# A change to a kernel

A Trainium2 kernel in raw Bass. Each change is traced through the code before it is run; then its result is given, and at the end why.

## The inputs

The reference program's inputs, by name, type and shape:

~~~text
x: float32 [6250, 64]
src: int32 [200000]
dst: int32 [200000]
edge_attr_64: float32 [200000, 64]
L0_gnn_Wl1: float32 [64, 64]
L0_gnn_bl1: float32 [64]
L0_gnn_Wr1: float32 [64, 64]
L0_gnn_br1: float32 [64]
L0_gnn_We1: float32 [64, 64]
L0_gnn_att1: float32 [64]
L0_gnn_bo1: float32 [64]
L0_gnn_Wl2: float32 [64, 64]
L0_gnn_bl2: float32 [64]
L0_gnn_Wr2: float32 [64, 64]
L0_gnn_br2: float32 [64]
L0_gnn_We2: float32 [64, 64]
L0_gnn_att2: float32 [64]
L0_gnn_bo2: float32 [64]
L0_gnn_Wskip: float32 [64, 64]
L0_gnn_bskip: float32 [64]
L1_gnn_eps: float32 []
L1_gnn_W1: float32 [64, 64]
L1_gnn_b1: float32 [64]
L1_gnn_W2: float32 [64, 64]
L1_gnn_b2: float32 [64]
L1_gnn_gamma: float32 [64]
L1_gnn_beta: float32 [64]
L2_gnn_qk_w: float32 [64, 64]
L2_gnn_qk_b: float32 [64]
L2_gnn_v_w: float32 [64, 64]
L2_gnn_v_b: float32 [64]
L2_gnn_o_w: float32 [64, 64]
L2_gnn_o_b: float32 [64]
L2_gnn_ln_g: float32 [64]
L2_gnn_ln_b: float32 [64]
L3_gnn_W1: float32 [64, 128]
L3_gnn_b1: float32 [128]
L3_gnn_W2: float32 [128, 64]
L3_gnn_b2: float32 [64]
~~~

## The kernel

This version passes the check below. Parts that the changes do not touch are left out, as marked.

~~~python
import concourse.bass as bass
from concourse import mybir
from contextlib import ExitStack
import numpy as np
F32 = mybir.dt.float32
BF16 = mybir.dt.bfloat16
I32 = mybir.dt.int32
I16 = mybir.dt.int16
ALU = mybir.AluOpType
ACT = mybir.ActivationFunctionType
AX = mybir.AxisListType
P = 128
N = 6250
D = 64
E = 200000
NT = -(-N // P)
NP = NT * P
GE = 512
# ... lines 19 to 21 left out
NGC = -(-NG // P)
NGP = NGC * P
TG = 4
RING = 8
DRAIN = 4
TURN = 4
HB = 2 * NT
HALF = P // 2
# ... lines 30 to 42 left out
ODD = TAIL - WOVEN * RING
NWC = -(-NW // P)
# ... lines 45 to 48 left out
FREE = 16
# ... lines 50 to 54 left out
class Kit:
# ... lines 56 to 58 left out
    def sb(self, name, shape, dt=F32, ctx=None):
        return (ctx or self.ctx).enter_context(self.nc.sbuf_tensor(name, shape, dt))
    def ps(self, name, shape, dt=F32, ctx=None):
        return (ctx or self.ctx).enter_context(self.nc.psum_tensor(name, shape, dt))
    def sem(self, name):
        self.sems.append(self.held.enter_context(self.nc.semaphore(name)))
        return self.sems[-1]
def clear_gone(pool, k):
    for sem in k.gone_sems:
# ... lines 68 to 91 left out
def layer_norm(nc, k, tag, src, dst, tmp, st, relu_in=False, relu_out=False, add_to=None, filled=0):
    s_in, s_off, s_sq, s_var, s_sd = (k.sem(tag + x) for x in ("_in", "_off", "_sq", "_var", "_sd"))
# ... lines 94 to 96 left out
    with ExitStack() as own:
        bank = k.ps(tag + "_bank", [P, 512], F32, own)
# ... lines 99 to 147 left out
def linear(nc, k, tag, h, w_d, width, out, ident, ring=None, rows_d=None, src_d=None, code_d=None):
    s_w, s_one = k.sem(tag + "_w"), k.sem(tag + "_one")
    s_turned, s_ht, s_made, s_out = (k.sem(tag + x) for x in ("_turned", "_ht", "_made", "_out"))
    groups = tile_groups()
    last = len(groups) - 1
# ... lines 153 to 215 left out
        sb = lambda n, s, d=F32: k.sb("adj_" + n, s, d, ctx)
        self.low = sb("low", [P, NCH + SPARE])
# ... lines 218 to 224 left out
        self.tiles = sb("tiles", [P, 2, NT, WT, WD], BF16)
class Ring:
    def __init__(self, k, tag, ctx):
        self.rows = k.sb(tag + "_rows", [P, RING, GC, D + 1], F32, ctx)
        self.idx = k.sb(tag + "_idx", [P, RING, GC], I32, ctx)
        sem = lambda n: k.ctx.enter_context(k.nc.semaphore(f"{tag}_{n}"))
# ... lines 231 to 235 left out
def store_rows(sp, ring, rows_d, xlr, s_evacuated):
    for a, z in PIECES:
        sp.wait_ge(s_evacuated, z)
        at = slice(a * TG, min(z * TG, NT))
# ... lines 240 to 244 left out
    return sp.snap(group, min_val=0, max_val=NG - 1)
def first_indices(sp, tag, words, ring, src_d):
    pair, group = sp.alloc_register(tag + "_first_pair"), sp.alloc_register(tag + "_first_group")
# ... lines 248 to 266 left out
def prologue(nc, k, ins, x, h, square, stats, vec, eps_sb, identb, iota_node, turns_sb, dst16_d, code_d, scr_d, mm_d, plan, xlr,
             ring, rows_d, xr_d):
    ident, ones = k.ident, k.ones
# ... lines 270 to 274 left out
    s_16, s_out, s_code, s_code_turned, s_code_i = (
        k.sem("pro_" + n) for n in ("dst16", "stored", "code", "code_turned", "code_int"))
    s_off, s_sq, s_var, s_sd, s_h = (k.sem("pro_" + n) for n in ("off", "squared", "var", "sd", "normed"))
    s_one, s_turned, s_ht, s_made, s_evac = (k.sem("pro_" + n) for n in ("one_row", "turned", "ht", "made", "evacuated"))
# ... lines 279 to 288 left out
    low, key, winbase, iota_lo, iota_key, wtab = (plan.low, plan.key, plan.winbase, plan.iota_lo, plan.iota_key,
# ... lines 290 to 293 left out
    with ExitStack() as own:
        sb = lambda n, sh, d=F32: k.sb("pro_" + n, sh, d, own)
# ... lines 296 to 301 left out
        whole = sb("whole", [P, 2, NGC])
# ... lines 303 to 329 left out
        first = sb("first", [P, NWC])
        last = sb("last", [P, NWC])
# ... lines 332 to 339 left out
        def load_chunks(sp):
            rows = ins["dst_row"].rearrange("(c e) -> c e", e=P)
# ... lines 342 to 344 left out
        def load_groups(sp):
            rows = ins["dst_row"].rearrange("(g e) -> g e", e=GE)
# ... lines 347 to 659 left out
def gat_edges(nc, k, tag, ea_d, src_d, dst16_d, code_d, rows_d, xr_d, we_d, att_d, acc, top, ident,
# ... lines 661 to 668 left out
    s_g, s_id, rows, idx = ring.s_g, ring.s_id, ring.rows, ring.idx
    s_hot = [k.sem(f"{tag}_hot_{x}") for x in ("first", "even", "odd")]
    s_used = [k.sem(f"{tag}_used_{x}") for x in ("first", "even", "odd")]
# ... lines 672 to 684 left out
    with ExitStack() as own:
        sb = lambda n, sh, d=F32: k.sb(f"{tag}_{n}", sh, d, own)
# ... lines 687 to 706 left out
        sps = [k.ps(f"{tag}_sps{j}", [P, 512], F32, own) for j in range(2)]
# ... lines 708 to 712 left out
        def _(sp):
# ... lines 714 to 717 left out
            group = sp.alloc_register(tag + "_group")
            pair = sp.alloc_register(tag + "_sp_pair")
# ... lines 720 to 732 left out
            def range_parts(u):
# ... lines 734 to 739 left out
                blocks = [sp.snap(half[0], min_val=0, max_val=HB), sp.snap(half[1], min_val=1, max_val=HB - 1)]
# ... lines 741 to 806 left out
        def _(dve):
            dve.sem_inc(s["sum"], FREE + 3)
# ... lines 809 to 843 left out
            pair = dve.alloc_register(tag + "_dve_pair")
# ... lines 845 to 866 left out
            def turn(i, woven):
                tiles = [dve.snap(r, min_val=0, max_val=IDLE) for r in carry]
                for u in range(TURN):
# ... lines 870 to 877 left out
                    near = dstb[:, bass.ds((i & 1) * TURN + u, 1), :].rearrange("p a e -> p (a e)") if woven else dstb[:, ODD + u, :]
# ... lines 879 to 943 left out
        def _(act):
            for n in ("fifth", "weight", "evac"):
                act.sem_inc(s[n], FREE)
            if second:
                for level in range(3):
                    for j, (a, z) in enumerate(PARTS):
# ... lines 950 to 952 left out
                        act.activation(part, rest[:, a:z, :] if level else xlr[:, a:z, D:2 * D], ACT.Copy).then_inc(s_part, 1)
# ... lines 954 to 963 left out
            act.sem_inc(s_empty, 2)
            act.sem_inc(s_stored, 16)
            def visit(step, u, drained=False):
# ... lines 967 to 971 left out
                act.activation(shrink[:, (u - 2) % 4:(u - 2) % 4 + 1], oldtop[:, (u - 2) % 4:(u - 2) % 4 + 1], ACT.Exp,
                               bias=newtop[:, j:j + 1], scale=-1.0)
                act.drain().then_inc(s["weight"], 1)
                if not drained:
                    j = u % 2
                    act.wait_ge(s["message"], count("message", step, 0))
                    act.wait_ge(s["score"], count("score", step, 2))
                    act.activation(relu[:, j, :], mps[j][:, 0:GE // 2], ACT.Copy, scale=0.2).then_inc(s["fifth"], 1)
                j = (u - 2) % 2
                act.wait_ge(s["turned"], count("turned", step, 2))
                act.wait_ge(s["sum"], count("sum", step, 4))
                act.activation(wtsT[:, j, :], tps[:], ACT.Copy).then_inc(s["evac"], 1)
            def empty(step, u, slot, part):
                act.wait_ge(s_window, step + 1)
                to = plan.tiles[:, bass.ds(slot, 1), :, part, :]
                act.activation(to.rearrange("p a h d -> p (a h) d"),
                               counts[u % 2][:, 0:WD * NT].rearrange("p (d h) -> p h d", h=NT), ACT.Copy).then_inc(s_empty, 1)
# ... lines 989 to 1004 left out
            def rest_and_drain(first_step, slot, first_part, parts):
# ... lines 1006 to 1020 left out
            with act.Fori(0, half - second) as i:
                slot = act.snap(i & 1, min_val=0, max_val=1)
# ... lines 1023 to 1034 left out
        def _(pe):
            pe.wait_ge(s_w, 32)
            for n in ("score", "turned"):
                pe.sem_inc(s[n], FREE)
            pe.sem_inc(s_set, 1)
            pe.wait_ge(s_set, 3)
            tails = pe.value_load(turns_sb[0:1, 0:1], min_val=1, max_val=(VTAB - TAIL) // TURN)
            for sem in s_used:
                pe.sem_inc(sem, 1)
# ... lines 1044 to 1046 left out
            def count_edges(step, bank):
# ... lines 1048 to 1060 left out
                pe.matmul(bank[:, 0:WD * NT], none[:, 0:P], none[:], start=False, stop=True).then_inc(s_window, 1)
            def turn(i, woven, first=False):
                visits(i * RING, RING, i, woven, first)
            def visits(first_step, many, filled, woven, first=False, back=None, slot=0):
                for u in range(many):
# ... lines 1066 to 1083 left out
                    pe.wait_ge(s["weight"], count("weight", step, 2))
                    pe.wait_ge(s["evac"], count("evac", step, 3))
# ... lines 1086 to 1090 left out
                    if not (first and u < 3):
                        pe.wait_ge(s["evac"], count("evac", step, 3))
# ... lines 1093 to 1097 left out
                        last.then_inc(s["sum"], 1)
# ... lines 1099 to 1104 left out
                    last.then_inc(s["score"], 1)
# ... lines 1106 to 1113 left out
            with pe.Fori(0, tails) as i:
                visits(i * TURN + TAIL, TURN, i + WOVEN, False, back=pe.snap(behind, min_val=ODD - 3, max_val=RING - 3),
                       slot=ODD)
                pe.reg_mov(behind, RING - 3)
            for u in range(DRAIN):
                step = tails * TURN + (TAIL + u)
                if u == 0:
# ... lines 1121 to 1126 left out
                    last.then_inc(s["score"], 1)
                if u < 2:
                    j = (u - 2) % 2
                    pe.wait_ge(s["weight"], count("weight", step, 2))
                    pe.wait_ge(s["evac"], count("evac", step, 3))
# ... lines 1132 to 1134 left out
                if u < 3:
                    j, v = (u - 3) % 2, ODD + (TURN + u - 3)
                    pe.wait_ge(s["evac"], count("evac", step, 3))
# ... lines 1138 to 1141 left out
                    last.then_inc(s["sum"], 1)
                count_edges(TAIL + u, counts[u % 2])
@phase
def gat_merge(nc, k, tag, acc, top, filled=0):
    s_diff, s_exp = k.sem(tag + "_merge_diff"), k.sem(tag + "_merge_exp")
    k.sems.append(k.adjacency_stored[0])
    with ExitStack() as own:
        odd = k.sb(tag + "_odd_top", [P, NT], F32, own)
# ... lines 1150 to 1153 left out
        scale = lambda p, j, a: fall[p, j, a:NT].unsqueeze(2).to_broadcast([p.stop - p.start, NT - a, D + 1])
        low, high, every = slice(0, HALF), slice(HALF, P), slice(0, P)
        bank = k.ps(tag + "_bank", [P, 512], F32, own)
# ... lines 1157 to 1164 left out
        def _(dve):
# ... lines 1166 to 1175 left out
            dve.wait_ge(s_exp, 1)
# ... lines 1177 to 1183 left out
        def _(act):
            act.wait_ge(s_diff, 1)
            act.activation(fall[:], fall[:], ACT.Exp).then_inc(s_exp, 1)
        if filled:
            @block.tensor
            def _(pe):
                pe.wait_ge(s_exp, 1)
                fill(pe, k, bank, filled)
def gat_mean(nc, k, acc, out, bias_sb, st, add=None):
    with nc.Block() as block:
        @block.vector
        def _(dve):
            whole = acc[:].rearrange("p (t b) f -> p t b f", b=2)[:, :, 0, :]
# ... lines 1197 to 1207 left out
def propagate(nc, k, tag, adj_d, src, parts, out, deg, scale=None, eps_sb=None, bias=None, out_d=None):
    HOLD = 4
    s_in = [k.sem(f"{tag}_in{j}") for j in range(HOLD)]
    s_scaled, s_part, s_rest, s_mm, s_st, s_out = (
        k.sem(tag + x) for x in ("_scaled", "_part", "_rest", "_mm", "_staged", "_out"))
    s_stored = k.sem(tag + "_stored")
    W = 3 * D + 1
# ... lines 1215 to 1217 left out
    with ExitStack() as own:
        adj = k.sb(tag + "_adj", [P, HOLD, NT * P], BF16, own)
# ... lines 1220 to 1228 left out
        def _(sp):
            def tile(t, b):
                sp.wait_ge(s_mm, t + 1)
                sp.dma_start(adj[:, b, :], adj_d[bass.ds(t, 1), :, :].rearrange("a p f -> (a p) f")).then_inc(s_in[b], 16)
# ... lines 1233 to 1237 left out
            if out_d is not None:
                for a, z in ((0, most), (most, full)):
                    sp.wait_ge(s_out, z + 2)
                    sp.dma_start(out_d[a * P:z * P, :].rearrange("(t p) f -> p t f", p=P), out[:, a:z, :]).then_inc(s_stored, 16)
                sp.wait_ge(s_out, NT + 2)
# ... lines 1243 to 1245 left out
        def _(pe):
            pe.sem_inc(s_mm, HOLD)
            pe.wait_ge(s_part, 5)
            def tile(t, turn, b):
                pe.wait_ge(s_st, t + 1)
                pe.wait_ge(s_in[b], turn * 16 + 16)
# ... lines 1252 to 1264 left out
        def _(act):
            act.sem_inc(s_st, 2)
# ... lines 1267 to 1274 left out
            def tile(t, b):
                act.wait_ge(s_mm, t + (HOLD + 1))
                act.wait_ge(s_out, t + 1)
                act.activation(stage[:, b % 2, :], banks[b % 2][:, 0:W], ACT.Copy).then_inc(s_st, 1)
# ... lines 1279 to 1284 left out
        def _(dve):
# ... lines 1286 to 1295 left out
            dve.sem_inc(s_out, 2)
# ... lines 1297 to 1302 left out
            def tile(t, b):
# ... lines 1304 to 1312 left out
                if eps_sb is not None:
                    dve.scalar_tensor_tensor(of_tile(out), of_tile(src), eps_sb[:, 0:1], tmp[:, b, :], ALU.mult, ALU.add
                                             ).then_inc(s_out, 1)
# ... lines 1316 to 1318 left out
                if bias is not None:
                    dve.scalar_tensor_tensor(of_tile(out), tmp[:, b, :], scale[:, bass.ds(t, 1)], of_tile(out), ALU.mult, ALU.add
                                             ).then_inc(s_out, 1)
                else:
                    dve.tensor_scalar(of_tile(out), tmp[:, b, :], scale[:, bass.ds(t, 1)], None, ALU.mult).then_inc(s_out, 1)
# ... lines 1324 to 1329 left out
def mlp(nc, k, tag, h, wa_d, hid, wb_d, bias_row, out, ident):
    s_w, s_one, s_turned, s_ht, s_first, s_hidden, s_made, s_out = (k.sem(tag + x) for x in (
# ... lines 1332 to 1334 left out
    last = len(groups) - 1
    with ExitStack() as own:
# ... lines 1337 to 1341 left out
        hidden = [k.ps(f"{tag}_hp{j}", [P, TG * P], F32, own) for j in range(2)]
        made = [k.ps(f"{tag}_mp{j}", [P, 512], F32, own) for j in range(2)]
# ... lines 1344 to 1352 left out
        def _(pe):
# ... lines 1354 to 1360 left out
            def first(g):
# ... lines 1362 to 1367 left out
            def second(g):
                a, z = groups[g]
                pe.wait_ge(s_hidden, g + 1)
                if g >= 2:
                    pe.wait_ge(s_out, g - 1)
# ... lines 1373 to 1380 left out
            for g in range(1, last + 3):
                if g <= last:
                    turn(g)
                if 1 <= g <= last + 1:
                    first(g - 1)
# ... lines 1386 to 1388 left out
        def _(act):
            for g, (a, z) in enumerate(groups):
# ... lines 1391 to 1394 left out
                act.activation(h2[0:hid, g % 2, 0:n], hidden[g % 2][0:hid, 0:n], ACT.Relu).then_inc(s_hidden, 1)
        @block.vector
        def _(dve):
# ... lines 1398 to 1401 left out
            def give(g):
                a, z = groups[g]
                dve.wait_ge(s_made, g + 1)
                dve.tensor_copy(out[:, a:z, 0:D], made[g % 2][:, 0:(z - a) * D].rearrange("p (t f) -> p t f", f=D)
                                ).then_inc(s_out, 1)
# ... lines 1407 to 1417 left out
def batch_norm(nc, k, z, h, x, ones, gb_d):
    s_g, s_sq, s_mm, s_var, s_sd, s_row, s_bp = (k.sem("bn_" + n) for n in
                                                 ("gb", "sq", "sums", "var", "sd", "row", "bcast"))
    s_off, s_squared, s_both = (k.sem("bn_" + n) for n in ("off", "squared", "both"))
    lastp = N - (NT - 1) * P
    with ExitStack() as own:
        sb = lambda n, s: k.sb("bn_" + n, s, F32, own)
        sq = sb("sq", [P, NT, D])
        both = sb("both", [P, NT, D])
        sums = sb("sums", [P, 2, D])
# ... lines 1428 to 1431 left out
        tot = k.ps("bn_tot", [P, 512], F32, own)
        bp = k.ps("bn_bp", [P, 512], F32, own)
# ... lines 1434 to 1439 left out
        def _(dve):
            dve.memset(sums[:], 0.0)
            dve.drain()
            dve.tensor_reduce(sums[:, 0, :], z[:, 0:NT - 1, :].rearrange("p t f -> p f t"), AX.X, ALU.add)
            dve.drain()
            dve.tensor_tensor(sums[0:lastp, 0, :], sums[0:lastp, 0, :], z[0:lastp, NT - 1, :], ALU.add)
# ... lines 1446 to 1453 left out
            dve.tensor_reduce(sums[:, 1, :], sq[:, 0:NT - 1, :].rearrange("p t f -> p f t"), AX.X, ALU.add)
            dve.drain()
            dve.tensor_tensor(sums[0:lastp, 1, :], sums[0:lastp, 1, :], sq[0:lastp, NT - 1, :], ALU.add)
# ... lines 1457 to 1476 left out
        def _(pe):
            for j in range(2):
                pe.wait_ge(s_sq, j + 1)
                pe.matmul(tot[:, 64 * j:64 * j + D], ones[:], sums[:, j, :], start=True, stop=True).then_inc(s_mm, 1)
            pe.wait_ge(s_row, 1)
            pe.matmul(bp[:, 0:2 * D], ones[0:1, :], row[:].rearrange("o a f -> o (a f)"), start=True, stop=True).then_inc(s_bp, 1)
# ... lines 1483 to 1494 left out
def keys_and_values(nc, k, h, w_d, keys, values, ident):
    s_w, s_one, s_turned, s_ht, s_keys, s_vals, s_kout, s_vout = (
        k.sem("kv_" + x) for x in ("w", "one", "turned", "ht", "keys", "values", "keys_out", "values_out"))
    groups = tile_groups()
    last = len(groups) - 1
    with ExitStack() as own:
# ... lines 1501 to 1503 left out
        turned = [k.ps(f"kv_tp{j}", [P, TG * P], F32, own) for j in range(2)]
        kp = [k.ps(f"kv_kp{j}", [P, TG * P], F32, own) for j in range(2)]
        vp = [k.ps(f"kv_vp{j}", [P, 512], F32, own) for j in range(2)]
# ... lines 1507 to 1516 left out
        def _(pe):
# ... lines 1518 to 1524 left out
            def apply(g):
# ... lines 1526 to 1528 left out
                if g >= 2:
                    pe.wait_ge(s_kout, g - 1)
                    pe.wait_ge(s_vout, g - 1)
                    pe.nop(nofuse=True)
# ... lines 1533 to 1537 left out
                op.then_inc(s_vals, 1)
            turn(0)
            fill(pe, k, kp[1], 10)
            pe.wait_ge(s_w, 48)
            pe.wait_ge(s_one, 1)
            for g in range(1, last + 1):
                turn(g)
                apply(g - 1)
            apply(last)
        @block.scalar
        def _(act):
            for g, (a, z) in enumerate(groups):
                act.wait_ge(s_turned, g + 1)
                if g >= 2:
                    act.wait_ge(s_vals, g - 1)
                n = (z - a) * P
                act.activation(ht[0:D, g % 2, 0:n], turned[g % 2][0:D, 0:n], ACT.Copy).then_inc(s_ht, 1)
        @block.vector
        def _(dve):
            dve.memset(ht[D:D + 1, :, :], 1.0).then_inc(s_one, 1)
            for g, (a, z) in enumerate(groups):
                n = (z - a) * P
                dve.wait_ge(s_keys, g + 1)
                dve.tensor_copy(keys[:, a:z, :].rearrange("p t n -> p (t n)"), kp[g % 2][:, 0:n]).then_inc(s_kout, 1)
                dve.wait_ge(s_vals, g + 1)
                dve.tensor_copy(values[:, a:z, :].rearrange("p t f -> p (t f)"), vp[g % 2][:, 0:(z - a) * D]
                                ).then_inc(s_vout, 1)
@phase
def attention(nc, k, adj_d, keys, values, out, ident, ones):
# ... lines 1567 to 1635 stand in the diff
            with sp.Fori(0, GROUPS // 2 - 1) as i:
                ask_next(i * 2 + 2, 0)
# ... lines 1638 to 1761 stand in the diff
            dve.tensor_reduce(pick[:], ident[:].rearrange("p (a b) -> p a b", b=32)[:, :, 0], AX.X, ALU.add)
            dve.memset(five[:], 5.0)
# ... lines 1764 to 1796 stand in the diff
                dve.drain()
                dve.reciprocal(den[:, 1, 0:tiles], den[:, 0, 0:tiles])
# ... lines 1799 to 1823 stand in the diff
        @block.vector
        def _(dve):
            if scale is not None:
                dve.tensor_tensor(y[:], y[:], scale[:].unsqueeze(1).to_broadcast([P, NT, D]), ALU.mult)
                dve.drain()
                dve.tensor_tensor(y[:], y[:], shift[:].unsqueeze(1).to_broadcast([P, NT, D]), ALU.add)
                dve.drain()
            dve.tensor_tensor(x[:], x[:], y[:], ALU.add)
@phase
def degree_scale(nc, k, deg, dinv):
    s_d, s_r = k.sem("deg_plus"), k.sem("deg_root")
    with nc.Block() as block:
        @block.gpsimd
        def _(pool):
            clear_gone(pool, k)
        @block.vector
        def _(dve):
            dve.tensor_scalar(deg[:, 0:NT], deg[:, 0:NT], 1.0, None, ALU.add).then_inc(s_d, 1)
            dve.wait_ge(s_r, 1)
            dve.reciprocal(dinv[:, 0:NT], dinv[:, 0:NT])
        @block.scalar
        def _(act):
            act.wait_ge(s_d, 1)
            act.activation(dinv[:, 0:NT], deg[:, 0:NT], ACT.Sqrt).then_inc(s_r, 1)
STAGE = "full"
def build(nc, ins, out_d, stage):
    ctx = ExitStack()
    with ctx:
        k = Kit(nc, ctx)
        dram = lambda n, s, d: nc.dram_tensor(n, s, d).ap()
# ... lines 1854 to 1859 left out
        adj_d = dram("adj_scr", (NT, P, NT * P), BF16)
# ... lines 1861 to 1864 left out
        ones = k.sb("ones", [P, P])
# ... lines 1866 to 1871 left out
        k.ones, k.ident = ones, ident
# ... lines 1873 to 1875 left out
        with ExitStack() as lay:
            plan = Counting(k, lay)
            g = node("g_sb", lay)
            for n in (1, 2):
                tag = f"gat{n}"
                with ExitStack() as edges:
# ... lines 1882 to 1890 left out
                    gat_edges(nc, k, tag, ins["ea"], ins["src_g"], dst16_d.rearrange("(g e) -> g e", e=GE), code_d,
                              rows_d, xr_d, ins[f"we{n}"], ins[f"att{n}"], acc, top, ident, iota_node, turns, plan, adj_d, n - 1,
# ... lines 1893 to 1915 left out
        with ExitStack() as own:
            parts = node("gin_parts", own, 3 * D + 1, BF16)
            propagate(nc, k, "gin_sum", adj_d, h, parts, z, deg, eps_sb=eps_sb)
        mlp(nc, k, "gin_mlp", z, ins["gin_w1"], D, ins["gin_w2"], 1, z, ident)
        batch_norm(nc, k, z, h, x, ones, ins["gin_gb"])
# ... lines 1921 to 1924 left out
        with ExitStack() as own:
            keys = k.sb("keys", [P, NT, P], F32, own)
            values = node("values", own)
            keys_and_values(nc, k, h, ins["w_qkv"], keys, values, ident)
            attention(nc, k, adj_d, keys, values, z, ident, ones)
            linear(nc, k, "o_lin", z, ins["w_o"], D, values, ident)
            add_pair(nc, k, z, values, h)
# ... lines 1932 to 1939 left out
        propagate(nc, k, "gcn1_sum", adj_d, h, parts, z, None, scale=dinv)
        mlp(nc, k, "gcn_mlp", z, ins["gcn_w1"], P, ins["gcn_w2"], 0, h, ident)
        propagate(nc, k, "gcn2_sum", adj_d, h, parts, x, None, scale=dinv, bias=vec["gcn_b2"], out_d=out_d)
# ... lines 1943 to 1999 left out
def kernel(**inputs):
# ... lines 2001 to 2004 left out
    ins = {n: nc.dram_tensor(f"in_{n}", v.shape, mybir.dt.from_np(v.dtype), kind="ExternalInput").ap()
# ... lines 2006 to 2010 left out
~~~

## The check

Each version is built for the chip and then run in the instruction-level simulator with its race detector on. The run must end, and the outputs must be finite and agree with the reference within bounds. A version can fail by a data race, a semaphore race, a deadlock, NaN or inf, wrong values, a read of memory that it has not written, or a refusal by the build. The simulator fills memory that was never written with NaN and refuses most reads of bytes that still belong to an earlier tile. The race detector takes semaphore waits and drains, with what follows from them, as order. Queue order serves between TensorE's matmuls and transposes, except in the row-tile case below; on another engine it does not order a compute instruction's write after an earlier compute instruction's read, whatever the distance. It also counts as data races, when nothing orders them, two engines on one PSUM bank and 32-partition quadrant, reads included; two matmuls from different row tiles of one tiling mode into one bank and quadrant; and two Pool instructions in which different Q7 cores both read or both write the same 16 partitions, the cores being counted from each operand's start partition. A wait on an engine's compute instruction covers its earlier compute instructions. Most reads of SBUF or PSUM bytes last written under another tensor's name are refused, padding included.

## Change 1, to the kernel above

~~~diff
--- before.py
+++ after.py
@@ -1567,69 +1567,84 @@
     GT = 4
     GROUPS = NT // GT
     LAST = NT - GROUPS * GT
-    PIECE = 7
-    NPC = NT // PIECE
-    SLOTS_IN = 4
-    Q = 4
-    quads = [(a, min(a + Q, NT)) for a in range(0, NT, Q)]
-    NQD = len(quads)
+    W = GT * P
+    U = 2 * W
     END = NT - 1
+    UNITS = END // 2
+    FEW = END // (2 * GT)
+    PIECE = 8
+    NPC = END // PIECE
+    ES, WS, TS = 4, 6, 4
+    LAG = 4
     AHEAD = 64
-    PAIRS = NT // 2
-    LOWS = END // Q * (Q - 1)
     LOW, HIGH = float(np.exp(-5.0)), float(np.exp(5.0))
     s_set, s_ask = k.sem("at_set"), [k.sem(f"at_ask{j}") for j in range(2)]
-    s_in = [k.sem(f"at_in{j}") for j in range(SLOTS_IN)]
-    s_low, s_late, s_sum = k.sem("at_low"), k.sem("at_late"), k.sem("at_sum")
-    s_score, s_exp, s_clip, s_weight, s_quad, s_evac, s_fold, s_out = (
-        k.sem("at_" + n) for n in ("score", "exp", "clipped", "weight", "quad", "evac", "folded", "out"))
+    s_in = [k.sem(f"at_in{j}") for j in range(NPC)]
+    s_low, s_late, s_sum, s_ones = (k.sem("at_" + n) for n in ("low", "late", "sum", "ones"))
+    s_score, s_exp, s_clip, s_weight, s_value, s_evac, s_fold, s_out = (
+        k.sem("at_" + n) for n in ("score", "exp", "clipped", "weight", "value", "evac", "folded", "out"))
     with ExitStack() as own:
         fold = k.sb("at_fold", [P, D], F32, own)
         pick = k.sb("at_pick", [P, 1], F32, own)
         five = k.sb("at_five", [P, 1], F32, own)
         minus = k.sb("at_minus", [P, 1], F32, own)
         ask = k.sb("at_ask", [P, 2, GT, P], F32, own)
-        adj = k.sb("at_adj", [P, SLOTS_IN, GT, PIECE * P], BF16, own)
-        ex = k.sb("at_ex", [P, 5, GT * P], F32, own)
-        wt = k.sb("at_wt", [P, 9, GT * P], F32, own)
-        two = k.sb("at_two", [P, 8, GT * P], F32, own)
-        sums = k.sb("at_sums", [P, GT * P], F32, own)
-        dens = k.sb("at_dens", [P, GT * P], F32, own)
+        adj = k.sb("at_adj", [P, GT, NT * P], BF16, own)
+        ex = k.sb("at_ex", [P, ES, GT, 2, P], F32, own)
+        ex_end = k.sb("at_ex_end", [P, W], F32, own)
+        wt = k.sb("at_wt", [P, WS, GT, 2, P], F32, own)
+        wt_end = k.sb("at_wt_end", [P, W], F32, own)
+        two = k.sb("at_two", [P, TS, GT, 2, P], F32, own)
+        sums = k.sb("at_sums", [P, W], F32, own)
+        dens = k.sb("at_dens", [P, W], F32, own)
         den = k.sb("at_den", [P, 2, GT], F32, own)
-        sps = [k.ps(f"at_s{j}", [P, 512], F32, own) for j in range(4)]
-        vps = k.ps("at_v", [P, 512], F32, own)
-        dps = k.ps("at_d", [P, 512], F32, own)
-        fps = k.ps("at_f", [P, 512], F32, own)
+        sps = [k.ps(f"at_s{j}", [P, U], F32, own) for j in range(2)]
+        vps = [k.ps(f"at_v{j}", [P, W], F32, own) for j in range(2)]
+        dps = k.ps("at_d", [P, W], F32, own)
+        fps = k.ps("at_f", [P, W], F32, own)
         block = own.enter_context(nc.Block())
         @block.gpsimd
         def _(pool):
             clear_gone(pool, k)
-        ex_slot = lambda c: c % 4 if c < END else 4
-        wt_slot = lambda c: c % 8 if c < END else 8
         folded = fps[:, 0:GT * (D + 1)].rearrange("p (a f) -> p a f", f=D + 1)
-        def weights_of(g, c):
-            return g * NT + (c + 1 + AHEAD)
-        def lows_of(g, c):
-            return g * LOWS + ((c // Q * (Q - 1) + c % Q if c >= 0 else c + 1) + 1 + FREE)
-        def directs_of(g, q):
-            return g * NQD + (q + 1 + FREE)
-        def sums_of(g, pair):
-            return g * PAIRS + (pair + 1 + FREE)
-        def quads_of(g, j):
-            return g * NQD + (j + 1 + FREE)
+        def units_in(tiles):
+            return UNITS if tiles == GT else FEW
+        def end_score(tiles):
+            return fps[:, W - tiles * P:W]
+        def blocks(u, tiles):
+            if tiles == GT:
+                return [(2 * u + h, h, slice(0, GT)) for h in range(2)]
+            return [(2 * GT * u + 2 * q + h, h, slice(q, q + 1)) for q in range(GT) for h in range(2)]
+        def turned_unit(bank):
+            return bank[:].rearrange("p (h a d) -> p a h d", h=2, d=P)
+        def flat(unit):
+            return unit.rearrange("p a h d -> p (a h d)")
+        def is_direct(u):
+            return u % 4 == 3
+        def units_of(g, u):
+            return g * (UNITS + 1) + (u + 1 + AHEAD)
+        def lows_of(g, u):
+            return g * (UNITS // 4 * 3) + ((u // 4 * 3 + u % 4) + 1 + AHEAD)
+        def directs_of(g, u):
+            return g * (UNITS // 4 + 1) + (u // 4 + 1 + AHEAD)
+        def sums_of(g, j):
+            return g * (UNITS // 2) + (j + 1)
+        def ones_of(g, jj):
+            return g * (UNITS // 4 + 1) + (jj + 1 + AHEAD)
+        def back(g, u, slots):
+            return units_of(g, u - slots) if u >= slots else units_of(g, u + UNITS - slots - (UNITS + 1))
         @block.sync
         def _(sp):
             def group(g, tiles):
                 for p in range(NPC):
-                    free = weights_of(g, p * PIECE - 22) if p >= 4 else weights_of(g, p * PIECE - 15 if p < 3 else -22)
-                    sp.wait_ge(s_weight, free)
-                    sp.dma_start(adj[:, p % SLOTS_IN, 0:tiles, :],
-                                 adj_d[bass.ds(g * GT, tiles), :, p * PIECE * P:(p + 1) * PIECE * P].rearrange("a p f -> p a f")
-                                 ).then_inc(s_in[p % SLOTS_IN], 16)
-            def ask_next(g, slot):
-                sp.wait_ge(s_score, (g - 1) * NT)
+                    sp.wait_ge(s_weight, units_of(g, (4 * p + 3 if p < NPC - 1 else UNITS) - (UNITS + 1)))
+                    at = slice(p * PIECE * P, ((p + 1) * PIECE if p < NPC - 1 else NT) * P)
+                    sp.dma_start(adj[:, 0:tiles, at], adj_d[bass.ds(g * GT, tiles), :, at].rearrange("a p f -> p a f")
+                                 ).then_inc(s_in[p], 16)
+            def ask_next(g, slot, tiles=GT):
+                sp.wait_ge(s_score, units_of(g - 2, UNITS))
                 sp.nop(nofuse=True)
-                sp.dma_start(ask[:, slot, :, :], keys[:, bass.ds(g * GT, GT), :]).then_inc(s_ask[slot], 16)
+                sp.dma_start(ask[:, slot, 0:tiles, :], keys[:, bass.ds(g * GT, tiles), :]).then_inc(s_ask[slot], 16)
             for slot in range(2):
                 sp.dma_start(ask[:, slot, :, :], keys[:, slot * GT:slot * GT + GT, :]).then_inc(s_ask[slot], 16)
             group(0, GT)
@@ -1638,124 +1653,179 @@
                 group(i * 2 + 1, GT)
                 ask_next(i * 2 + 3, 1)
                 group(i * 2 + 2, GT)
-            sp.wait_ge(s_score, (GROUPS - 1) * NT)
-            sp.dma_start(ask[:, 0, 0:LAST, :], keys[:, GROUPS * GT:NT, :]).then_inc(s_ask[0], 16)
+            ask_next(GROUPS, 0, LAST)
             group(GROUPS - 1, GT)
             group(GROUPS, LAST)
         @block.tensor
         def _(pe):
-            pe.sem_inc(s_quad, FREE)
+            pe.sem_inc(s_score, AHEAD)
+            pe.sem_inc(s_value, AHEAD)
+            pe.sem_inc(s_ones, AHEAD)
             pe.wait_ge(s_set, 1)
-            def scores(g, j, tiles, odd):
-                for c in range(*quads[j]):
-                    if c % Q == Q - 1:
-                        pe.wait_ge(s_exp, directs_of(g, c // Q - 1 if c >= Q else -2))
-                    elif c == 0:
-                        pe.wait_ge(s_exp, directs_of(g, -1))
+            def score(g, u, tiles, odd):
+                if u == UNITS:
+                    if tiles == GT:
+                        pe.wait_ge(s_out, g + 1)
+                    pe.matmul(end_score(tiles), keys[0:D, END, :], ask[0:D, odd, 0:tiles, :].rearrange("p a n -> p (a n)"),
+                              start=True, stop=True).then_inc(s_score, 1)
+                    return
+                if u < 2:
+                    if u == 0:
+                        pe.wait_ge(s_low, lows_of(g, UNITS - 2 - UNITS))
                     else:
-                        pe.wait_ge(s_low, lows_of(g, c - Q))
-                    rows = slice(c % 2 * D, c % 2 * D + D)
-                    pe.matmul(sps[c % 4][:, 0:tiles * P], keys[rows, c, :],
-                              ask[rows, odd, 0:tiles, :].rearrange("p a n -> p (a n)"),
-                              start=True, stop=True).then_inc(s_score, 1)
-            def total(g, j, tiles):
-                a, z = quads[j]
+                        pe.wait_ge(s_exp, directs_of(g, UNITS - 1) - (UNITS // 4 + 1))
+                elif is_direct(u - 2):
+                    pe.wait_ge(s_exp, directs_of(g, u - 2))
+                else:
+                    pe.wait_ge(s_low, lows_of(g, u - 2))
+                for c, h, at in blocks(u, tiles):
+                    rows = slice(h * D, h * D + D)
+                    last = pe.matmul(sps[u % 2][:, h * W + at.start * P:h * W + at.stop * P], keys[rows, c, :], ask[rows, odd, 0:tiles, :].rearrange("p a n -> p (a n)"),
+                                     start=True, stop=True)
+                last.then_inc(s_score, 1)
+            def value(g, u, tiles, odd):
                 w = tiles * P
-                if j == 0:
+                if u == 0:
                     pe.wait_ge(s_evac, g + 1)
-                pe.wait_ge(s_weight, weights_of(g, z - 1))
-                if j == NQD - 1:
+                pe.wait_ge(s_weight, units_of(g, units_in(tiles) if u == UNITS else u))
+                if u == UNITS:
                     for h in range(2):
                         at = slice(h * w // 2, (h + 1) * w // 2)
-                        pe.matmul(vps[h * D:h * D + D, at], values[:, END, :], wt[:, wt_slot(END), at], start=False, stop=True)
-                    for h in range(4):
-                        at = slice(h * w // 4, (h + 1) * w // 4)
-                        last = pe.matmul(dps[32 * h:32 * h + 32, at], ones[:, 0:32], wt[:, wt_slot(END), at],
-                                         start=False, stop=True)
-                    last.then_inc(s_quad, 1)
-                    return
-                for c in range(a, z):
-                    h = c % 2
-                    last = pe.matmul(vps[h * D:h * D + D, 0:w], values[:, c, :], wt[:, wt_slot(c), 0:w],
-                                     start=(c < 2), stop=False)
-                if j % 2 == 1:
-                    pe.wait_ge(s_sum, sums_of(g, z // 2 - 1))
-                    for h in range(4):
-                        last = pe.matmul(dps[32 * h:32 * h + 32, 0:w], ones[:, 0:32], two[:, (j // 2 % 2) * 4 + h, 0:w],
-                                         start=(j == 1), stop=False)
-                last.then_inc(s_quad, 1)
+                        last = pe.matmul(vps[odd][h * D:h * D + D, at], values[:, END, :], wt_end[:, at], start=False, stop=True)
+                else:
+                    for c, h, at in blocks(u, tiles):
+                        last = pe.matmul(vps[odd][h * D:h * D + D, 0:w], values[:, c, :], wt[:, u % WS, at, h, :],
+                                         start=(c < 2), stop=False)
+                last.then_inc(s_value, 1)
+            def total(g, jj, tiles):
+                w = tiles * P
+                if jj == 0:
+                    pe.wait_ge(s_evac, g + 2)
+                if tiles == GT:
+                    pe.wait_ge(s_sum, sums_of(g, 2 * jj + 1))
+                    for i in range(4):
+                        last = pe.matmul(dps[32 * i:32 * i + 32, 0:w], ones[:, 0:32],
+                                         two[:, (2 * jj + i // 2) % TS, :, i % 2, :], start=(jj == 0), stop=False)
+                else:
+                    pe.wait_ge(s_sum, sums_of(g, jj))
+                    for i in range(2 * GT):
+                        last = pe.matmul(dps[32 * (i % 4):32 * (i % 4) + 32, 0:w], ones[:, 0:32],
+                                         two[:, jj % TS, i // 2, i % 2, :], start=(jj == 0 and i < 4), stop=False)
+                last.then_inc(s_ones, 1)
+            def total_end(tiles):
+                w = tiles * P
+                for h in range(4):
+                    at = slice(h * w // 4, (h + 1) * w // 4)
+                    last = pe.matmul(dps[32 * h:32 * h + 32, at], ones[:, 0:32], wt_end[:, at], start=False, stop=True)
+                last.then_inc(s_ones, 1)
             def turn_back(g, tiles):
-                pe.wait_ge(s_evac, g + 2)
+                pe.wait_ge(s_evac, g + 3)
                 pe.wait_ge(s_out, g + 1)
+                pe.wait_ge(s_exp, directs_of(g, UNITS))
                 for a in range(tiles):
                     at = slice(a * P, a * P + P)
                     pe.matmul(folded[:, a, 0:D], sums[:, at], fold[:], start=True, stop=True)
                     last = pe.matmul(folded[:, a, D:D + 1], dens[:, at], pick[:], start=True, stop=True)
                 last.then_inc(s_fold, 1)
+            def close(g, odd):
+                for u in range(UNITS + 1 - LAG, UNITS + 1):
+                    value(g, u, GT, odd)
             def group(g, turn, tiles, odd, first=False):
                 pe.wait_ge(s_ask[odd], turn * 16 + 16)
-                pe.nop(nofuse=True)
-                for j in range(NQD):
-                    scores(g, j, tiles, odd)
-                    if j >= 2:
-                        total(g, j - 2, tiles)
+                n = units_in(tiles)
+                for u in range(n):
+                    score(g, u, tiles, odd)
+                    if u >= LAG:
+                        value(g, u - LAG, tiles, odd)
+                        if tiles == GT and (u - LAG) % 4 == 1 and u - LAG >= 5:
+                            total(g, (u - LAG) // 4 - 1, tiles)
                     elif not first:
-                        total(g - 1, NQD - 2 + j, GT)
-                    if j == 3 and not first:
+                        value(g - 1, u + UNITS + 1 - LAG, GT, 1 - odd)
+                        if u == 0:
+                            total(g - 1, UNITS // 4 - 2, GT)
+                        if u == LAG - 1:
+                            total(g - 1, UNITS // 4 - 1, GT)
+                            total_end(GT)
+                    if u == (9 if tiles == GT else n - 1) and not first:
                         turn_back(g - 1, GT)
+                score(g, UNITS, tiles, odd)
+                if tiles == GT:
+                    value(g, UNITS - LAG, tiles, odd)
             group(0, 0, GT, 0, True)
             with pe.Fori(0, GROUPS // 2 - 1) as i:
                 group(i * 2 + 1, i, GT, 1)
                 group(i * 2 + 2, i + 1, GT, 0)
             group(GROUPS - 1, GROUPS // 2 - 1, GT, 1)
             group(GROUPS, GROUPS // 2, LAST, 0)
-            total(GROUPS, NQD - 2, LAST)
-            total(GROUPS, NQD - 1, LAST)
+            for u in range(FEW - LAG, FEW):
+                value(GROUPS, u, LAST, 0)
+            for jj in range(FEW // 2):
+                total(GROUPS, jj, LAST)
+            value(GROUPS, UNITS, LAST, 0)
+            total_end(LAST)
             turn_back(GROUPS, LAST)
             fill(pe, k, sps[0], 12)
         @block.scalar
         def _(act):
-            act.sem_inc(s_exp, FREE)
-            act.sem_inc(s_low, FREE)
-            act.sem_inc(s_evac, 1)
+            act.sem_inc(s_exp, AHEAD)
+            act.sem_inc(s_low, AHEAD)
+            act.sem_inc(s_evac, 2)
             act.wait_ge(s_set, 1)
-            def evacuate(g, tiles):
+            def evacuate(g, tiles, odd):
                 w = tiles * P
-                act.wait_ge(s_quad, quads_of(g, NQD - 1))
+                last = UNITS if tiles == GT else FEW
+                act.wait_ge(s_value, units_of(g, last))
+                act.wait_ge(s_ones, ones_of(g, UNITS // 4 if tiles == GT else FEW // 2))
                 act.wait_ge(s_fold, g + 1)
                 act.nop(nofuse=True)
-                act.activation(sums[:, 0:w], vps[:, 0:w], ACT.Copy)
+                act.activation(sums[:, 0:w], vps[odd][:, 0:w], ACT.Copy)
                 act.activation(dens[:, 0:w], dps[:, 0:w], ACT.Copy).then_inc(s_evac, 1)
-            def direct(g, c, w):
-                act.wait_ge(s_score, g * NT + (c + 1))
-                act.wait_ge(s_weight, weights_of(g, c - 4 if 4 <= c < END else c - 5 if c < 4 else -1))
-                act.activation(ex[:, ex_slot(c), 0:w], sps[c % 4][:, 0:w], ACT.Exp, scale=1.0 / 8.0).then_inc(s_exp, 1)
-            def low(g, c, w):
-                act.wait_ge(s_score, g * NT + (c + 1))
-                act.wait_ge(s_weight, weights_of(g, c - 4 if c >= 4 else c - 5))
-                act.activation(ex[:, ex_slot(c), 0:w], sps[c % 4][:, 0:w], ACT.Relu, bias=five[:], scale=1.0 / 8.0
-                               ).then_inc(s_low, 1)
-            def late(g, c, w):
-                act.wait_ge(s_low, lows_of(g, c))
-                act.activation(ex[:, ex_slot(c), 0:w], ex[:, ex_slot(c), 0:w], ACT.Exp, bias=minus[:]).then_inc(s_late, 1)
-            def group(g, tiles, first=False):
-                w = tiles * P
-                for c in range(0, END, Q):
-                    low(g, c, w)
-                    low(g, c + 1, w)
-                    late(g, c, w)
-                    low(g, c + 2, w)
-                    late(g, c + 1, w)
-                    direct(g, c + 3, w)
-                    late(g, c + 2, w)
-                    if c == Q and not first:
-                        evacuate(g - 1, GT)
-                direct(g, END, w)
-            group(0, GT, True)
-            with act.Fori(1, GROUPS) as g:
-                group(g, GT)
-            group(GROUPS, LAST)
-            evacuate(GROUPS, LAST)
+            def direct(g, u):
+                act.wait_ge(s_score, units_of(g, u))
+                act.wait_ge(s_weight, back(g, u, ES))
+                act.activation(ex[:, u % ES, :, :, :], turned_unit(sps[u % 2]), ACT.Exp, scale=1.0 / 8.0).then_inc(s_exp, 1)
+            def direct_end(g, tiles):
+                act.wait_ge(s_score, units_of(g, units_in(tiles)))
+                act.wait_ge(s_weight, units_of(g - 1, UNITS))
+                act.activation(ex_end[:, 0:tiles * P], end_score(tiles), ACT.Exp, scale=1.0 / 8.0).then_inc(s_exp, 1)
+            def low(g, u):
+                act.wait_ge(s_score, units_of(g, u))
+                act.wait_ge(s_weight, back(g, u, ES))
+                act.activation(ex[:, u % ES, :, :, :], turned_unit(sps[u % 2]), ACT.Relu, bias=five[:], scale=1.0 / 8.0).then_inc(s_low, 1)
+            def late(g, u):
+                act.wait_ge(s_low, lows_of(g, u))
+                act.activation(flat(ex[:, u % ES]), flat(ex[:, u % ES]), ACT.Exp, bias=minus[:]).then_inc(s_late, 1)
+            def group(g, odd, first=False):
+                for u in range(0, UNITS, 4):
+                    low(g, u)
+                    low(g, u + 1)
+                    late(g, u)
+                    low(g, u + 2)
+                    late(g, u + 1)
+                    direct(g, u + 3)
+                    late(g, u + 2)
+                    if u == 4 and not first:
+                        evacuate(g - 1, GT, 1 - odd)
+                direct_end(g, GT)
+            group(0, 0, True)
+            with act.Fori(0, GROUPS // 2 - 1) as i:
+                group(i * 2 + 1, 1)
+                group(i * 2 + 2, 0)
+            group(GROUPS - 1, 1)
+            low(GROUPS, 0)
+            low(GROUPS, 1)
+            late(GROUPS, 0)
+            low(GROUPS, 2)
+            late(GROUPS, 1)
+            direct(GROUPS, 3)
+            late(GROUPS, 2)
+            low(GROUPS, 4)
+            evacuate(GROUPS - 1, GT, 1)
+            low(GROUPS, 5)
+            late(GROUPS, 4)
+            direct_end(GROUPS, LAST)
+            late(GROUPS, 5)
+            evacuate(GROUPS, LAST, 0)
         @block.vector
         def _(dve):
             dve.tensor_tensor(fold[:], ident[:, 0:D], ident[:, D:P], ALU.add)
@@ -1764,33 +1834,45 @@
             dve.memset(minus[:], -5.0)
             dve.drain().then_inc(s_set, 1)
             dve.sem_inc(s_weight, AHEAD)
-            dve.sem_inc(s_sum, FREE)
             dve.sem_inc(s_out, 1)
             dve.sem_inc(s_fold, 1)
-            def clip(g, c, w):
-                e = ex[:, ex_slot(c), 0:w]
-                dve.wait_ge(s_exp, directs_of(g, c // Q))
+            def clip(g, u):
+                e = flat(ex[:, u % ES])
+                dve.wait_ge(s_exp, directs_of(g, u))
                 dve.tensor_scalar(e, e, HIGH, LOW, ALU.min, ALU.max).then_inc(s_clip, 1)
-            def weigh(g, c, tiles):
-                p = c // PIECE
-                whole = c % Q == Q - 1 or c == END
-                view = lambda s: s.rearrange("p (a d) -> p a d", d=P)
-                w = view(wt[:, wt_slot(c), 0:tiles * P])
-                e = view(ex[:, ex_slot(c), 0:tiles * P])
-                a = adj[:, p % SLOTS_IN, 0:tiles, (c % PIECE) * P:(c % PIECE + 1) * P]
-                if c % PIECE == 0:
-                    dve.wait_ge(s_in[p % SLOTS_IN], g * (16 if p == 3 else 32) + 16 * (1 + p // 4))
-                dve.wait_ge(s_quad, quads_of(g, c // Q - 2) if 8 <= c < END else quads_of(g, c // Q - 3) if c < 8 else quads_of(g, -1))
-                if whole:
-                    dve.wait_ge(s_clip, g * NQD + (c // Q + 1))
+            def clip_end(g, tiles):
+                e = ex_end[:, 0:tiles * P]
+                dve.wait_ge(s_exp, directs_of(g, UNITS if tiles == GT else 4 * (FEW // 4)))
+                dve.tensor_scalar(e, e, HIGH, LOW, ALU.min, ALU.max).then_inc(s_clip, 1)
+            def near(u, tiles):
+                if tiles == GT:
+                    return adj[:, :, 2 * u * P:2 * (u + 1) * P]
+                return adj[:, 0, 2 * GT * u * P:2 * GT * (u + 1) * P].rearrange("p (q d) -> p q d", q=GT)
+            def weigh(g, u, tiles):
+                piece = u // 4 if tiles == GT else u
+                view = lambda s: s.rearrange("p a h d -> p a (h d)")
+                w, e, a = view(wt[:, u % WS]), view(ex[:, u % ES]), near(u, tiles)
+                dve.wait_ge(s_in[piece], g * 16 + 16)
+                dve.wait_ge(s_value, back(g, u, WS))
+                if is_direct(u):
+                    dve.wait_ge(s_clip, directs_of(g, u) - AHEAD)
                     dve.tensor_tensor(w, e, a, ALU.mult).then_inc(s_weight, 1)
                 else:
-                    dve.wait_ge(s_late, lows_of(g, c) - FREE)
+                    dve.wait_ge(s_late, lows_of(g, u) - AHEAD)
                     dve.scalar_tensor_tensor(w, e, HIGH, a, ALU.min, ALU.mult).then_inc(s_weight, 1)
-            def join(g, c, w):
-                dve.wait_ge(s_weight, weights_of(g, c + 1))
-                dve.tensor_tensor(two[:, c // 2 % 8, 0:w], wt[:, wt_slot(c), 0:w], wt[:, wt_slot(c + 1), 0:w], ALU.add
-                                  ).then_inc(s_sum, 1)
+            def weigh_end(g, tiles):
+                view = lambda s: s[:, 0:tiles * P].rearrange("p (a d) -> p a d", d=P)
+                dve.wait_ge(s_in[NPC - 1], g * 16 + 16)
+                dve.wait_ge(s_value, units_of(g - 1, UNITS))
+                dve.wait_ge(s_ones, ones_of(g - 1, UNITS // 4))
+                dve.wait_ge(s_clip, directs_of(g, UNITS if tiles == GT else 4 * (FEW // 4)) - AHEAD)
+                dve.tensor_tensor(view(wt_end[:]), view(ex_end[:]), adj[:, 0:tiles, END * P:NT * P], ALU.mult
+                                  ).then_inc(s_weight, 1)
+            def join(g, j):
+                dve.wait_ge(s_weight, units_of(g, 2 * j + 1))
+                jj = j // 2
+                dve.wait_ge(s_ones, ones_of(g, jj - 2) if j >= TS else ones_of(g, jj + UNITS // 4 - 2 - (UNITS // 4 + 1)))
+                dve.tensor_tensor(flat(two[:, j % TS]), flat(wt[:, 2 * j % WS]), flat(wt[:, (2 * j + 1) % WS]), ALU.add).then_inc(s_sum, 1)
             def finish(g, tiles):
                 dve.wait_ge(s_fold, g + 2)
                 dve.tensor_scalar(den[:, 0, 0:tiles], folded[:, 0:tiles, D], 1e-30, None, ALU.max)
@@ -1799,25 +1881,37 @@
                 dve.drain()
                 dve.tensor_tensor(out[:, bass.ds(g * GT, tiles), :], folded[:, 0:tiles, 0:D],
                                   den[:, 1, 0:tiles].unsqueeze(2).to_broadcast([P, tiles, D]), ALU.mult).then_inc(s_out, 1)
-            def group(g, tiles, first=False):
-                for c in range(0, END, Q):
-                    weigh(g, c, tiles)
-                    if c:
-                        join(g, c - 2, tiles * P)
-                    weigh(g, c + 1, tiles)
-                    clip(g, c + 3, tiles * P)
-                    weigh(g, c + 2, tiles)
-                    join(g, c, tiles * P)
-                    weigh(g, c + 3, tiles)
-                    if c == 5 * Q and not first:
+            def group(g, first=False):
+                for u in range(0, UNITS, 4):
+                    weigh(g, u, GT)
+                    if u:
+                        join(g, u // 2 - 1)
+                    weigh(g, u + 1, GT)
+                    clip(g, u + 3)
+                    weigh(g, u + 2, GT)
+                    join(g, u // 2)
+                    weigh(g, u + 3, GT)
+                    if u == 12 and not first:
                         finish(g - 1, GT)
-                clip(g, END, tiles * P)
-                join(g, END - 2, tiles * P)
-                weigh(g, END, tiles)
-            group(0, GT, True)
+                clip_end(g, GT)
+                join(g, UNITS // 2 - 1)
+                weigh_end(g, GT)
+            group(0, True)
             with dve.Fori(1, GROUPS) as g:
-                group(g, GT)
-            group(GROUPS, LAST)
+                group(g)
+            weigh(GROUPS, 0, LAST)
+            weigh(GROUPS, 1, LAST)
+            clip(GROUPS, 3)
+            weigh(GROUPS, 2, LAST)
+            join(GROUPS, 0)
+            weigh(GROUPS, 3, LAST)
+            weigh(GROUPS, 4, LAST)
+            join(GROUPS, 1)
+            clip_end(GROUPS, LAST)
+            weigh(GROUPS, 5, LAST)
+            finish(GROUPS - 1, GT)
+            join(GROUPS, 2)
+            weigh_end(GROUPS, LAST)
             finish(GROUPS, LAST)
 def add_wide(nc, k, x, y, scale=None, shift=None, relu=False):
     with nc.Block() as block:
~~~

### Trace

1. Hunks in order.
- Constants: with NT=49, W=512, U=1024, END=48, GROUPS=12, LAST=1, UNITS=24, FEW=6, NPC=6, ES/WS/TS=4/6/4, LAG=4, AHEAD=64. Semaphores: `s_in` becomes six, `s_ones` is new, `s_quad` becomes `s_value`.
- Buffers: `adj` whole-row, `ex`, `wt`, `two` in units of two tiles, new `ex_end`, `wt_end`; PSUM `sps` 2x2 banks, `vps` 2, `dps` 1, `fps` 1.
- Helpers: new count functions `units_of`, `ones_of`, `back`; `lows_of`, `directs_of`, `sums_of` rewritten.
- sync: piece loads per group and `ask_next`.
- tensor: `score`, `value`, `total`, `total_end`, `turn_back`, a new tail.
- scalar: `low`, `late`, `direct`, `direct_end`, `evacuate`, a hand-written last group.
- vector: `weigh`, `clip_end`, `weigh_end`, `join`, a hand-written last group.

2. Space. PSUM is 4+2+1+1 = 8 banks, exactly the 8 of the Trainium skill's PSUM page. SBUF: 50176+16384+2048+24576+2048+16384 = 111616 B against 28672+10240+18432+16384 = 73728 B, so 37888 B more per partition. The lines that allocate the other live tensors are left out, so the total cannot be formed.

3. Are the row tiles kept apart in `score`? Rows are `slice(h * D, h * D + D)` and columns begin at `h * W`, so bank h of `sps[u % 2]` only sees row tile h. In the last group columns are `h*512 + q*128`, again bank h. This closes.

4. Score bank reuse. For u=2, `pe.wait_ge(s_low, lows_of(g, 0))` covers the read of unit 0; for u=5, `directs_of(g, 3)` covers the direct read. For u=0 of group 12: lows_of(12,-2) = 216+(-3+2)+1+64 = 280 = 64+12*18, reachable. For u=1: 84+5+1+64-7 = 147, which is the sixth direct of group 11. Both hold.

5. Weights and joins on the vector queue. `weigh(6)` rewrites `wt` slot 0, which `join(0)` read on the same engine. `join(1)` comes before it and waits for `units_of(g, 3)`, the increment of `weigh(3)`, issued after `join(0)`; that wait covers the read. `weigh(10)` on slot 4 follows `join(3)`, which waits on `weigh(7)`, later than `join(2)`. The group wrap keeps slots aligned because 24 is a multiple of 6. `join(g, 0)` waits for ones_of(g,-3), the fifth total of the previous group, which read `two` slot 0 last. Ordered.

6. Middle trip, g=5. `turn_back(4)` at u=9 waits `s_evac` >= 7; `evacuate(4)` is the fifth, giving 2+5 = 7, issued after the u=4 block on ScalarE, whose scores up to 7 are already issued. `s_out` >= 5 needs `finish(3)`. `s_exp` >= directs_of(4,24) = 28+71 = 99 = 64+5*7. All reachable. The end score of g=5 waits `s_out` >= 6, which is `finish(4)`, at u=12 on the vector queue; PE has issued all 24 unit scores by then, so nothing circles.

7. Does the end score of the last group collide on `fps` with `finish(11)`? `if tiles == GT` drops the `s_out` wait, and both touch one bank. `finish(GROUPS - 1, GT)` stands after `clip_end(GROUPS, LAST)` on the vector queue, and `clip_end` waits for directs_of(12,4) = 84+2+64 = 150, the increment of `direct_end`. That in turn waits on `s_score` for the end score. So matmul, ScalarE read and vector read are chained, and columns 384:512 miss the folded 0:260. No conflict.

8. Last-group totals of the other semaphores. `s_value`: 64+300+7 = 371 against units_of(12,6) = 300+71 = 371. `s_ones`: 64+84+3+1 = 152 against ones_of(12,3) = 84+68 = 152. `s_fold` 13 for `evacuate(12)`: 1+12. `s_evac` 15 for `turn_back(12)`: 2+13. `s_out` 13: 1+12. `s_clip`: 84+2 = 86 against 150-64 = 86. All exact.

9. Does `s_exp` reach the wait in `turn_back(GROUPS, LAST)`? The line is `pe.wait_ge(s_exp, directs_of(g, UNITS))`, with no case for the short group. With g=12, u=24: 12*(24//4+1) + (24//4+1+64) = 84+71 = 155.

The increments of `s_exp` are `act.sem_inc(s_exp, AHEAD)` = 64, then six `direct` and one `direct_end` per full group: 12*7 = 84. Group 12 has only `direct(GROUPS, 3)` and `direct_end(GROUPS, LAST)`, which is 2. `low` signals `s_low` and `late` signals `s_late`. The sum is 64+84+2 = 150.

The full-group loop count is right: group 0, `act.Fori(0, 5)` with two groups each, group 11, so twelve. `clip_end` uses `4 * (FEW // 4)` for the short group, giving 150, which agrees that 150 is the last value. Thus 155 is never met.

10. What follows from it. PE stops in `turn_back(12)` after its waits on `s_evac` 15 and `s_out` 13 have passed. `finish(12)` waits `s_fold` >= 14, whose fourteenth increment is the one `turn_back(12)` would make; there is none. Both engines remain in the block. No later instruction in the phase increments `s_exp`, and ScalarE's queue ends at `evacuate(GROUPS, LAST, 0)`.

11. Remaining places. In the sync queue, piece p of group g waits for the last reader of that piece in group g-1; for p=5 it waits `units_of(g, -1)`, which is `weigh_end` of g-1. Group 12 reads one piece per unit, `piece = u`, eight tiles each, matching `2 * GT * u * P`. `ask_next(g, ...)` waits for all scores of g-2. The last layout (q, h, d) agrees between `near`, `blocks` and `turned_unit`. These close.

12. Weighing: the ring, bank and slot orders traced all hold. The one fault is the wait of 155 against a final 150 in the last `turn_back`, and it is certain on every schedule. The SBUF total stays open but shows no sign of overflow in the printed lines. The forecast is a hang at the end of attention.

Verdict before the run: it deadlocks (chance of passing: 3 in 100).

### Result

The version deadlocked.

~~~text
DeadlockException: Deadlock detected!
simulate(): machine quiescent with 41 timeline(s) still parked — deadlock:
  core 0 I-14130: parked on SemWait { wait: SyncWait { sync_type: semaphore, id: 223, ant_name: Some("at_exp"), wait_mode: sem_ge_imm, wait_value: Some(155), wait_reg: None }, receive_overhead_ns: 29 }
  core 0 I-15402: parked on SemWait { wait: SyncWait { sync_type: semaphore, id: 218, ant_name: Some("at_folded"), wait_mode: sem_ge_imm, wait_value: Some(14), wait_reg: None }, receive_overhead_ns: 7 }
[cut]
~~~

## Trying a fix

Step 9 found this fault: the `at_exp` wait for 155 is the one in `turn_back(GROUPS, LAST)`, and `at_folded` 14 is `finish(GROUPS, LAST)` stuck behind it, as step 10 says. The cut message names 41 timelines. The wait needs the short-group index that `clip_end` uses.

~~~diff
--- before.py
+++ after.py
@@ -1722,5 +1722,5 @@
                 pe.wait_ge(s_evac, g + 3)
                 pe.wait_ge(s_out, g + 1)
-                pe.wait_ge(s_exp, directs_of(g, UNITS))
+                pe.wait_ge(s_exp, directs_of(g, UNITS if tiles == GT else 4 * (FEW // 4)))
                 for a in range(tiles):
                     at = slice(a * P, a * P + P)
~~~

The last wait becomes 84+2+64 = 150, the increment of `direct_end(GROUPS, LAST)`, so `turn_back(12)` still follows the read of the end score and can now start. Full groups keep their counts, and no space is added. `weigh_end` and `clip_end` already use short-group indices. The remaining risk is a race or wrong value in the short group's tail that the hang concealed; the counts recounted there match, so a pass is likely. Chance of passing: 85 in 100.

The patched version passed the check.

The run confirms that the corrected wait is reachable and that the short group's tail passes the check; the patched version was not run on a chip. The patch cures the fault and gives up nothing of the change. The corrected wait adds no order: `evacuate` follows `direct_end` on ScalarE, and `s_evac` already covers it, so deleting the line looks sufficient, untested. No other printed place needs mending. The try says that the cut message names 41 timelines; it counts 41, and the part shown names two.

## Why change 1 failed

The rule comes from the code's own counts: a wait above every value its semaphore reaches never ends. Before the change the last group ran the same `group` body as the others, narrower but with as many signals, so one count formula served every group. `turn_back` had no such wait, because `fps` held only the folded sums. A chip would hang too: the debugging page of the Trainium skill lists unsatisfiable semaphore waits as a cause. Not run there.

The trace in hindsight. Steps 9 and 10 decided it, and both hold. Step 2 left the SBUF total open because other allocations are left out; the build reached simulation, which settles that space sufficed. The orders that steps 3, 5, 7 and 11 closed are kept in the patched version, which raised no race.

To carry over. When a new last group issues fewer signalling instructions than the full groups, recount each semaphore's final value against every wait that the short group reaches, including waits inside helpers shared with the full groups.
